# A change to a kernel

A Trainium2 kernel in raw Bass for eight cores. Each change is traced through the code before it is run; then its result is given, and at the end why.

## The inputs

From the reference program:

~~~python
kernel_name = 'mk_seq_postln_d1_jaxref_1024_683f3a'
def setup_inputs(seed: int = 0):
    np.random.seed(seed)
    _w = jnp.asarray
    def _L0_attn_setup():
        import jax, jax.numpy as jnp
        import numpy as np
        DIM = 1024
        NUM_HEADS = 16
        NUM_KV_HEADS = 2
        HEAD_DIM = DIM // NUM_HEADS
        REPEATS = NUM_HEADS // NUM_KV_HEADS
        WINDOW = 256
        HALF = WINDOW // 2
        BATCH, SEQ = (2, 2048)
        key = jax.random.key(seed)
        ks = jax.random.split(key, 9)
        sc = 1.0 / np.sqrt(DIM)
        return {'x': jax.random.normal(ks[0], (BATCH, SEQ, DIM), jnp.float32), 'Wq': jax.random.normal(ks[1], (DIM, NUM_HEADS * HEAD_DIM), jnp.float32) * sc, 'bq': jax.random.normal(ks[2], (NUM_HEADS * HEAD_DIM,), jnp.float32) * 0.01, 'Wk': jax.random.normal(ks[3], (DIM, NUM_KV_HEADS * HEAD_DIM), jnp.float32) * sc, 'bk': jax.random.normal(ks[4], (NUM_KV_HEADS * HEAD_DIM,), jnp.float32) * 0.01, 'Wv': jax.random.normal(ks[5], (DIM, NUM_KV_HEADS * HEAD_DIM), jnp.float32) * sc, 'bv': jax.random.normal(ks[6], (NUM_KV_HEADS * HEAD_DIM,), jnp.float32) * 0.01, 'Wo': jax.random.normal(ks[7], (DIM, DIM), jnp.float32) * sc, 'bo': jax.random.normal(ks[8], (DIM,), jnp.float32) * 0.01}
    _L0_attn_in = _L0_attn_setup()
    def _L0_ffn_setup():
        import jax, jax.numpy as jnp
        import numpy as np
        DIM = 1024
        def _reference_tuple_inner(x, W_r, W_k, W_v, mu_r, mu_k):
            B, T, C = x.shape
            x_prev = jnp.concatenate([jnp.zeros((B, 1, C), x.dtype), x[:, :-1, :]], axis=1)
            xr = mu_r * x + (1.0 - mu_r) * x_prev
            xk = mu_k * x + (1.0 - mu_k) * x_prev
            r = jax.nn.sigmoid(jnp.einsum('btc,dc->btd', xr, W_r))
            k = jnp.einsum('btc,dc->btd', xk, W_k)
            k_act = jnp.square(jax.nn.relu(k))
            out = r * jnp.einsum('btc,dc->btd', k_act, W_v)
            new_state = x[:, -1, :]
            return (out, new_state)
        key = jax.random.key(seed)
        ks = jax.random.split(key, 6)
        B, T, C = (8, 2048, DIM)
        x = jax.random.normal(ks[0], (B, T, C), dtype=jnp.float32)
        s = 1.0 / np.sqrt(C)
        W_r = jax.random.uniform(ks[1], (C, C), jnp.float32, -s, s)
        W_k = jax.random.uniform(ks[2], (C, C), jnp.float32, -s, s)
        W_v = jax.random.uniform(ks[3], (C, C), jnp.float32, -s, s)
        mu_r = jax.random.uniform(ks[4], (C,), jnp.float32)
        mu_k = jax.random.uniform(ks[5], (C,), jnp.float32)
        return {'x': x, 'W_r': W_r, 'W_k': W_k, 'W_v': W_v, 'mu_r': mu_r, 'mu_k': mu_k}
    _L0_ffn_in = _L0_ffn_setup()
    _d = {
        "L0_attn_x": _L0_attn_in["x"],
        "L0_attn_Wq": _L0_attn_in["Wq"],
        "L0_attn_bq": _L0_attn_in["bq"],
        "L0_attn_Wk": _L0_attn_in["Wk"],
        "L0_attn_bk": _L0_attn_in["bk"],
        "L0_attn_Wv": _L0_attn_in["Wv"],
        "L0_attn_bv": _L0_attn_in["bv"],
        "L0_attn_Wo": _L0_attn_in["Wo"],
        "L0_attn_bo": _L0_attn_in["bo"],
        "L0_ffn_W_r": _L0_ffn_in["W_r"],
        "L0_ffn_W_k": _L0_ffn_in["W_k"],
        "L0_ffn_W_v": _L0_ffn_in["W_v"],
        "L0_ffn_mu_r": _L0_ffn_in["mu_r"],
        "L0_ffn_mu_k": _L0_ffn_in["mu_k"],
    }
    _x0 = _d["L0_attn_x"]
    _d["L0_attn_x"] = jax.random.normal(jax.random.fold_in(jax.random.key(seed), 1), (4, 4096, 1024), dtype=_x0.dtype)
    del _x0
    return _d
~~~

## The kernel

This version passes the check below.

~~~python
import numpy as np
import concourse.bass as bass
import concourse.mybir as mybir
from concourse.bass_utils import run_bass_kernel_spmd
from contextlib import ExitStack
F32 = mybir.dt.float32
BF16 = mybir.dt.bfloat16
AF = mybir.ActivationFunctionType
ALU = mybir.AluOpType
D = 1024
KC = 8
B_ = 4
S = 4096
T = 2048
NT = 17
NB = 33
NKEY = 19
XC = 192 + T + 128
NP = 4 * NB
NH = 8
F0 = 54
FP = 14
NSLOT = F0 + FP * NH + 6
BIG = 1.0e30
XW = (512, 512, 512, 512, 320)
QLO = (128, 0, 0, 0, 0)
QHI = (512, 512, 512, 512, 192)
GSLOT = (None, 4, 20, 32, 44)
BT = 18
def plan_units():
    units, slot_units = [], {n: [] for n in range(-1, NSLOT)}
    def put(n, u):
        slot_units[n].append(len(units))
        units.append(u)
    put(-1, ("K", 0, 0))
    for dc in range(3):
        put(-1, ("q", 0, dc))
    todo = {0: [("q", 0, 3), ("q", 0, 4)], 1: [("q", 0, 5), ("q", 0, 6)], 2: [("q", 0, 7), ("V", 0, 0)]}
    todo.update({3: [("W", 0, 0)], 4: [("W", 0, 1)]})
    for g in range(1, 5):
        free = [n for n in range(GSLOT[g], NSLOT) if n not in (15, 16, 18, 19)]
        us = [("K", g, 0), ("V", g, 0), ("W", g, 0), ("W", g, 1)] + [("q", g, dc) for dc in range(8)]
        for n, u in zip(free, us):
            todo.setdefault(n, []).append(u)
    ffn = [("k", j) for j in range(4)] + [(a, t, nh) for a in "rv" for t in range(2) for nh in range(2)]
    for n in range(NSLOT):
        for u in todo.get(n, ()):
            put(n, u)
        tau, i = divmod(n - 10, 8)
        if 1 <= tau < NT and i in (0, 1):
            put(n, ("o", tau, i))
        if n in (15, 16):
            put(n, ("o", 0, n - 15))
        b, i = divmod(n - 2, 4)
        if 0 <= b < BT and n > 2:
            if n == 3:
                put(n, ("T", 0, 0))
            put(n, ("Tt"[i % 2], b, i // 2))
        h, f = divmod(n - F0, FP)
        if 0 <= h < NH and f < 12:
            u = ffn[f]
            put(n, ("k", h, u[1]) if u[0] == "k" else (u[0], 2 * h + u[1], u[2]))
    return units, slot_units
UNITS, SLOT = plan_units()
INDEX = {u: k for k, u in enumerate(UNITS)}
def plan_rows():
    used, sq1, y, sq2, fin = set(), [], [], [], []
    def place(n):
        while n in used and n < NP:
            n += 1
        used.add(n)
        return n
    tau = r = 0
    while tau < NT or r < 2 * NH:
        first = 17 if tau == 0 else 8 * tau + 12
        second = F0 + FP * (r // 2) + 11 + 2 * (r % 2)
        if r == 2 * NH or (tau < NT and first <= second):
            sq1.append(place(first))
            y.append(place(sq1[-1] + 2))
            tau += 1
        else:
            sq2.append(place(second))
            fin.append(place(sq2[-1] + 2))
            r += 1
    return sq1, y, sq2, fin
SQ1, YOUT, SQ2, FIN = plan_rows()
def plan_y():
    slots = {}
    for tau in range(NT):
        h = max(tau - 1, 0) // 2
        free = F0 + FP * (h - 1) - 9 if h >= 1 else 0
        slots.setdefault(max(YOUT[tau] + 1, free), []).append(tau)
    return slots
YT = plan_y()
BY_ACT = "KVqkrT"
ACT_COUNT, DVE_COUNT = [], []
for _u in UNITS:
    ACT_COUNT.append((ACT_COUNT[-1] if ACT_COUNT else 0) + (_u[0] in BY_ACT))
    DVE_COUNT.append((DVE_COUNT[-1] if DVE_COUNT else 0) + (_u[0] not in BY_ACT))
def build_nc():
    nc = bass.Bass("TRN2", target_bir_lowering=False)
    st = ExitStack()
    def dram(name, shape, kind="ExternalInput"):
        return nc.dram_tensor(name, shape, F32, kind=kind)
    def sb(name, shape, dt=BF16):
        return st.enter_context(nc.sbuf_tensor(name, shape, dt))
    def sem(name):
        return st.enter_context(nc.semaphore(name))
    xt_in = [dram("xt%d" % g, [4, 128, 2, XW[g]]) for g in range(5)]
    xres = dram("xres", [NT * 128, D])
    wq_in = dram("wq", [4, 128, KC, 256])
    wk_in = dram("wk", [128, KC, 128])
    wv_in = dram("wv", [128, KC, 128])
    wo_in = dram("wo", [KC, 128, D])
    wr_in = dram("wr", [KC, 128, D])
    wkf_in = dram("wkf", [KC, 128, D])
    wvf_in = dram("wvf", [KC, 128, D])
    cols_in = dram("cols", [128, 32])
    bo_in = dram("bo", [128, D])
    mask_in = dram("mask", [128, 2, 64])
    ident_in = dram("ident", [128, 256])
    out = dram("out", [T, D], "ExternalOutput")
    bufx = sb("bufx", [128, 2, KC, 512])
    bufq = sb("bufq", [128, KC, D])
    w16k = sb("w16k", [128, KC, 128])
    w16v = sb("w16v", [128, KC, 128])
    w16o = sb("w16o", [128, KC, D])
    w16r = sb("w16r", [128, KC, D])
    w16kf = sb("w16kf", [128, KC, D])
    w16vf = sb("w16vf", [128, KC, D])
    qy = sb("qy", [128, NT, 8, 128])
    k16 = sb("k16", [128, XC])
    vt = sb("vt", [128, 64 + XC + 64])
    v16 = sb("v16", [128, 2, NKEY, 128])
    p16 = sb("p16", [128, 2, 2, 2, 2, 320])
    pt = sb("pt", [128, 2, 2, 2, 5, 128])
    ao = sb("ao", [128, 2, 8, 128])
    zx = sb("zx", [128, 2, D], F32)
    yT = sb("yT", [128, 2, KC, 272])
    zb = sb("zb", [128, 2, D], F32)
    junk = sb("junk", [128, D])
    mask = sb("mask_s", [128, 2, 64])
    ident = sb("ident_s", [128, 256])
    cols = sb("cols_s", [128, 32], F32)
    bkm = sb("bkm", [128, 4], F32)
    nmax = sb("nmax", [128, 4, 2], F32)
    sall = sb("sall", [128, 2, 8], F32)
    rall = sb("rall", [128, 2, 8], F32)
    st1 = sb("st1", [128, 2, 12], F32)
    st2 = sb("st2", [128, 2, 12], F32)
    mhalf = sb("mhalf", [128, 1], F32)
    psc = st.enter_context(nc.psum_tensor("psc", [128, 4, 512], F32))
    po = st.enter_context(nc.psum_tensor("po", [128, 512], F32))
    pm = st.enter_context(nc.psum_tensor("pm", [128, 3, 512], F32))
    pm16 = pm[:, :, :].bitcast(BF16)
    xt = bufx
    krelu = vt[:, 0:1024].rearrange("p (a b) -> p a b", b=512)
    wq = [bufq[:, 2 * j:2 * j + 2, :].rearrange("p a (b c) -> p (a b) c", c=256) for j in range(4)]
    rows64, eye = ident[:, 0:128], ident[:, 128:256]
    qb = qy[:, :, :, :].rearrange("p t a b -> p (t a b)").rearrange("p (s a b) -> p s a b", a=8, b=64)
    xr = [bufx[:, 1 - h, 0:4, :].rearrange("p a (b c) -> p (a b) c", c=256) for h in range(2)]
    xk = [bufx[:, 1 - h, 4:8, :].rearrange("p a (b c) -> p (a b) c", c=256) for h in range(2)]
    kact = [bufq[:, 2 * h:2 * h + 2, :].rearrange("p a (b c) -> p (a b) c", c=256) for h in range(2)]
    th = [bufq[:, 4 + 2 * h:6 + 2 * h, :].bitcast(F32).rearrange("p a b -> p (a b)") for h in range(2)]
    bq_s, bk_s, bv_s = cols[:, 0:8], cols[:, 8:9], cols[:, 9:10]
    m_lo, m_hi = cols[:, 10:11], cols[:, 11:12]
    mur_s, muk_s = cols[:, 12:20], cols[:, 20:28]
    d_cols, d_mask, d_ident = sem("d_cols"), sem("d_mask"), sem("d_ident")
    d_bo = [sem("d_bo%d" % j) for j in range(2)]
    d_wk, d_wv, d_wo = sem("d_wk"), sem("d_wv"), sem("d_wo")
    d_wr, d_wkf, d_wvf = sem("d_wr"), sem("d_wkf"), sem("d_wvf")
    d_wq = [sem("d_wq%d" % j) for j in range(4)]
    d_xt = [sem("d_xt%d" % g) for g in range(5)]
    d_xres = [sem("d_xres%d" % j) for j in range(2)]
    d_out = [sem("d_out%d" % j) for j in range(2)]
    d_pt = [[sem("d_pt%d%d" % (r, j)) for j in range(2)] for r in range(2)]
    d_yT = [sem("d_yT%d" % j) for j in range(2)]
    s_qk, s_mm, s_av, s_lo = sem("s_qk"), sem("s_mm"), sem("s_av"), sem("s_lo")
    s_cst, s_mx, s_rc, s_nm = sem("s_cst"), sem("s_mx"), sem("s_rc"), sem("s_nm")
    s_ed, s_z2, s_pc, s_d, s_xk = sem("s_ed"), sem("s_z2"), sem("s_pc"), sem("s_d"), sem("s_xk")
    s_ka, s_xr = sem("s_ka"), sem("s_xr")
    s_ex, s_ea, s_ao, s_sq1 = sem("s_ex"), sem("s_ea"), sem("s_ao"), sem("s_sq1")
    s_y, s_sq2, s_o = sem("s_y"), sem("s_sq2"), sem("s_o")
    s_p, s_ln1, s_ln2 = sem("s_p"), sem("s_ln1"), sem("s_ln2")
    def key_group(b):
        return min((64 * b + 319) // 512, 4)
    def value_group(b):
        return min((b // 2 + 2 + b % 2) // 4, 4)
    def tensor(e):
        def qk(n):
            b, j = divmod(n, 4)
            if j == 0:
                e.wait_ge(s_ea, ACT_COUNT[INDEX[("K", key_group(b), 0)]])
            if b % 8 == 6 or b == 0:
                e.wait_ge(s_ea, ACT_COUNT[INDEX[("q", (b + 2) // 8, 2 * j + 1)]])
            if n >= 2:
                e.wait_ge(s_ex, n - 1)
            for g in range(2):
                e.matmul(psc[:, 2 * (n % 2) + g, 0:320],
                         qb[64 * g:64 * g + 64, b + 1, 2 * j:2 * j + 2, :],
                         k16[64 * g:64 * g + 64, 64 * b:64 * b + 320],
                         start=True, stop=False)
            for g in range(2):
                edges = psc[:, 2 * (n % 2) + g, 0:320].rearrange("p (c w) -> p c w", w=64)[:, 0:5:4, :]
                mm = e.matmul(edges, rows64[64 * g:64 * g + 64, :], mask[64 * g:64 * g + 64, :, :],
                              start=False, stop=True)
            mm.then_inc(s_qk, 1)
        def unit(u):
            kind, a, b = UNITS[u]
            bank = u % 3
            if u >= 3:
                if UNITS[u - 3][0] in BY_ACT:
                    e.wait_ge(s_ea, ACT_COUNT[u - 3])
                else:
                    e.wait_ge(s_ed, DVE_COUNT[u - 3])
            if kind in "Tt":
                g = "Tt".index(kind)
                if kind == "T":
                    e.wait_ge(s_nm, 2 * a + b + 1)
                src = p16[:, a % 2, b, g, :, :].rearrange("p s w -> p (s w)")
                for c in range(5):
                    mm = e.transpose(pm16[:, bank, 128 * c:128 * c + 128], src[:, 128 * c:128 * c + 128], eye)
            elif kind == "W":
                e.wait_ge(s_ea, ACT_COUNT[INDEX[("V", a, 0)]])
                if a == 0:
                    e.wait_ge(s_cst, 1)
                for c in range(-(-XW[a] // 128)):
                    lo = 512 * a + 64 - 64 * b + 128 * c
                    mm = e.transpose(pm16[:, bank, 128 * c:128 * c + 128], vt[:, lo:lo + 128], eye)
            elif kind in "KV":
                w, w_sem = (w16k, d_wk) if kind == "K" else (w16v, d_wv)
                if kind == "K":
                    e.wait_ge(d_xt[a], 64)
                if a == 0:
                    e.wait_ge(w_sem, 16)
                for kc in range(KC):
                    mm = e.matmul(pm[:, bank, 0:XW[a]], w[:, kc, :], xt[:, a % 2, kc, 0:XW[a]],
                                  start=(kc == 0), stop=(kc == KC - 1))
            elif kind == "q":
                if a == 0 and b % 2 == 0:
                    e.wait_ge(d_wq[b // 2], 16)
                for kc in range(KC):
                    mm = e.matmul(pm[:, bank, 0:QHI[a] - QLO[a]],
                                  wq[b // 2][:, kc, 128 * (b % 2):128 * (b % 2) + 128],
                                  xt[:, a % 2, kc, QLO[a]:QHI[a]],
                                  start=(kc == 0), stop=(kc == KC - 1))
            elif kind == "o":
                if b == 0:
                    e.wait_ge(s_ao, 2 * a + 1)
                if a == 0 and b == 0:
                    e.wait_ge(s_cst, 1)
                if a == 0 and b == 0:
                    e.wait_ge(d_wo, 128)
                for kc in range(KC):
                    mm = e.matmul(pm[:, bank, :], ao[:, a % 2, kc, :], w16o[:, kc, 512 * b:512 * b + 512],
                                  start=(kc == 0), stop=(kc == KC - 1))
            elif kind == "k":
                if b == 0:
                    e.wait_ge(s_xk, 8 * a + 8)
                if a == 0 and b == 0:
                    e.wait_ge(d_wkf, 128)
                for j in range(2):
                    dc = 2 * b + j
                    for kc in range(KC):
                        mm = e.matmul(pm[:, bank, 256 * j:256 * j + 256],
                                      w16kf[:, kc, 128 * dc:128 * dc + 128],
                                      xk[a % 2][:, kc, :],
                                      start=(kc == 0), stop=(kc == KC - 1))
            elif kind == "r":
                if a % 2 == 0 and b == 0:
                    e.wait_ge(s_xr, 8 * (a // 2) + 8)
                if a == 0 and b == 0:
                    e.wait_ge(d_wr, 128)
                for kc in range(KC):
                    mm = e.matmul(pm[:, bank, :],
                                  xr[(a // 2) % 2][:, kc, 128 * (a % 2):128 * (a % 2) + 128],
                                  w16r[:, kc, 512 * b:512 * b + 512],
                                  start=(kc == 0), stop=(kc == KC - 1))
            else:
                if a % 2 == 0 and b == 0:
                    e.wait_ge(s_ka, 4 * (a // 2) + 4)
                if a == 0 and b == 0:
                    e.wait_ge(d_wvf, 128)
                for kc in range(KC):
                    mm = e.matmul(pm[:, bank, :],
                                  kact[(a // 2) % 2][:, kc, 128 * (a % 2):128 * (a % 2) + 128],
                                  w16vf[:, kc, 512 * b:512 * b + 512],
                                  start=(kc == 0), stop=(kc == KC - 1))
            mm.then_inc(s_mm, 1)
        def av(b):
            r, k = b % 2, b // 2
            if b < BT:
                e.wait_ge(s_ea, ACT_COUNT[INDEX[("T", b, 1)]])
                e.wait_ge(s_ed, DVE_COUNT[INDEX[("t", b, 1)]])
            else:
                e.wait_ge(d_pt[r][0], 16 * ((b - BT) // 2 + 1))
                e.wait_ge(d_pt[r][1], 16 * ((b - BT) // 2 + 1))
            e.wait_ge(s_ed, DVE_COUNT[INDEX[("W", value_group(b), 1)]])
            if b >= 1:
                e.wait_ge(s_ao, b)
            even = [(0, 64, 2, k + r + 2), (0, 128, 0, k + r), (0, 128, 1, k + r + 1)]
            odd = [(0, 128, 3, k + 1), (0, 128, 4, k + 2), (64, 128, 2, k)]
            for kind, parts in enumerate((even, odd)):
                for m, (lo, hi, c, vc) in enumerate(parts):
                    if lo == 64:
                        e.wait_ge(s_lo, b + 1)
                    for g in range(2):
                        mm = e.matmul(po[64 * g:64 * g + 64, :].rearrange("p (s k q) -> p k s q", k=2, q=128)[:, kind, :, :],
                                      v16[lo:hi, (b + kind) % 2, vc, 64 * g:64 * g + 64],
                                      pt[lo:hi, r, :, g, c, :],
                                      start=(m == 0), stop=(m == 2),
                                      tile_position=(lo, 64 * g), skip_group_check=True)
                    if hi == 64:
                        mm.then_inc(s_lo, 1)
            mm.then_inc(s_av, 1)
        for u in SLOT[-1]:
            unit(u)
        e.wait_ge(d_mask, 16)
        e.wait_ge(d_ident, 16)
        qk(0)
        for n in range(NSLOT):
            if n < 3:
                for u in SLOT[n]:
                    unit(u)
            if n + 1 < NP:
                qk(n + 1)
            if n >= 3:
                for u in SLOT[n]:
                    unit(u)
            b, i = divmod(n - 7, 4)
            if 0 <= b < NB and i == 0:
                av(b)
    def scalar(e):
        e.add_instruction(mybir.InstLoadActFuncSet(
            name=nc.get_next_instruction_name(), act_func_set_id=0, ins=[], outs=[]))
        def exp_step(n):
            b, j = divmod(n, 4)
            e.wait_ge(s_mx, n + 1)
            if 2 <= b < BT + 2 and j % 2 == 0:
                e.wait_ge(s_mm, INDEX[("t", b - 2, j // 2)] + 1)
            if b >= BT + 2 and j % 2 == 0:
                e.wait_ge(d_pt[b % 2][j // 2], 16 * ((b - BT) // 2))
            for g in range(2):
                a = e.activation(p16[:, b % 2, j // 2, g, j % 2, :], psc[:, 2 * (n % 2) + g, 0:320], AF.Exp,
                                 bias=nmax[:, n % 4, g:g + 1],
                                 accum_out=sall[:, b % 2, 2 * j + g:2 * j + g + 1])
            a.then_inc(s_ex, 1)
        def evac(u):
            kind, a, b = UNITS[u]
            if kind not in BY_ACT:
                return
            src = pm[:, u % 3, :]
            e.wait_ge(s_mm, u + 1)
            if kind == "T":
                if a >= 2:
                    e.wait_ge(s_av, a - 1)
                e.activation(pt[:, a % 2, b, 0, :, :], pm16[:, u % 3, 0:640].rearrange("p (c q) -> p c q", q=128),
                             AF.Copy).then_inc(s_ea, 1)
            elif kind in "KV":
                if a == 0 and kind == "K":
                    e.wait_ge(s_cst, 1)
                if kind == "K":
                    dst = k16[:, 512 * a:512 * a + XW[a]]
                else:
                    dst = vt[:, 64 + 512 * a:64 + 512 * a + XW[a]]
                bias = bk_s if kind == "K" else bv_s
                edge = bkm[:, 0:2] if kind == "K" else bkm[:, 2:4]
                if a == 0:
                    e.activation(dst[:, 0:192], src[:, 0:192], AF.Identity, bias=edge[:, 0:1])
                    e.activation(dst[:, 192:512], src[:, 192:512], AF.Identity,
                                 bias=bias).then_inc(s_ea, 1)
                elif a == 4:
                    e.activation(dst[:, 0:192], src[:, 0:192], AF.Identity, bias=bias)
                    e.activation(dst[:, 192:320], src[:, 192:320], AF.Identity,
                                 bias=edge[:, 1:2]).then_inc(s_ea, 1)
                else:
                    e.activation(dst, src, AF.Identity, bias=bias).then_inc(s_ea, 1)
            elif kind == "q":
                w = QHI[a] - QLO[a]
                b0 = (512 * a + QLO[a] - 128) // 64
                e.activation(qb[:, b0 + 1:b0 + 1 + w // 64, b, :],
                             src[:, 0:w].rearrange("p (t c) -> p t c", c=64),
                             AF.Identity, bias=bq_s[:, b:b + 1]).then_inc(s_ea, 1)
            elif kind == "k":
                if a == 0 and b == 0:
                    e.wait_ge(s_mm, INDEX[("W", 1, 1)] + 1)
                if 4 * a + b >= 2:
                    e.wait_ge(s_ka, 4 * a + b - 1)
                e.activation(krelu[:, b % 2, :], src, AF.Relu).then_inc(s_ea, 1)
            else:
                if a >= 2 and b == 0:
                    e.wait_ge(s_ed, DVE_COUNT[INDEX[("v", a - 2, 1)]])
                e.activation(th[a % 2][:, 512 * b:512 * b + 512], src, AF.Tanh,
                             scale=0.5).then_inc(s_ea, 1)
        def ao_out(b):
            tau, half = divmod(b + 1, 2)
            e.wait_ge(s_av, b + 1)
            if tau >= 2 and half == 0:
                e.wait_ge(s_mm, INDEX[("o", tau - 2, 1)] + 1)
            e.activation(ao[:, tau % 2, :, 64 * half:64 * half + 64],
                         po[:, :].rearrange("p (a q) -> p a q", q=64), AF.Copy).then_inc(s_ao, 1)
        def square(u):
            kind, a, b = UNITS[u]
            if kind != "k":
                return
            e.wait_ge(s_ea, ACT_COUNT[u])
            if a >= 2 and b == 0:
                e.wait_ge(s_mm, INDEX[("v", 2 * (a - 2) + 1, 1)] + 1)
            e.activation(kact[a % 2][:, 2 * b:2 * b + 2, :],
                         krelu[:, b % 2, :].rearrange("p (a b) -> p a b", b=256),
                         AF.Square).then_inc(s_ka, 1)
        def squares_1(tau):
            before = sum(1 for m in SQ2 if m < SQ1[tau])
            e.wait_ge(s_ed, DVE_COUNT[INDEX[("o", tau, 1)]])
            if tau >= 1:
                e.wait_ge(s_sq1, tau)
            if before >= 1:
                e.wait_ge(s_sq2, before)
            if tau >= 2:
                e.wait_ge(s_ln1, tau - 1)
            e.activation(junk[:, :], zx[:, tau % 2, :], AF.Square,
                         accum_out=st1[:, tau % 2, 2:3]).then_inc(s_sq1, 1)
        def rows_y(tau):
            e.wait_ge(s_ln1, tau + 1)
            e.activation(qy[:, tau, :, :].rearrange("p a b -> p (a b)"), zx[:, tau % 2, :],
                         AF.Identity, scale=st1[:, tau % 2, 8:9],
                         bias=st1[:, tau % 2, 9:10]).then_inc(s_y, 1)
        def squares_2(r):
            before = sum(1 for m in SQ1 if m <= SQ2[r])
            e.wait_ge(s_z2, r + 1)
            e.wait_ge(s_sq1, before)
            if r >= 1:
                e.wait_ge(s_sq2, r)
            if r >= 2:
                e.wait_ge(s_ln2, r - 1)
            e.activation(junk[:, :], zb[:, r % 2, :], AF.Square,
                         accum_out=st2[:, r % 2, 2:3]).then_inc(s_sq2, 1)
        def rows_out(r):
            e.wait_ge(s_ln2, r + 1)
            e.activation(zb[:, r % 2, :], zb[:, r % 2, :], AF.Identity,
                         scale=st2[:, r % 2, 8:9], bias=st2[:, r % 2, 9:10]).then_inc(s_o, 1)
        for u in SLOT[-1]:
            evac(u)
        exp_step(0)
        for n in range(NSLOT):
            if n < 3:
                for u in SLOT[n]:
                    evac(u)
            if n + 1 < NP:
                exp_step(n + 1)
            for u in SLOT[n - 1]:
                square(u)
            b, i = divmod(n - 8, 4)
            if 0 <= b < NB and i == 0:
                ao_out(b)
            if n in SQ1:
                squares_1(SQ1.index(n))
            if n in YOUT:
                rows_y(YOUT.index(n))
            if n in SQ2:
                squares_2(SQ2.index(n))
            if n in FIN:
                rows_out(FIN.index(n))
            if n >= 3:
                for u in SLOT[n]:
                    evac(u)
    def vector(e):
        e.memset(vt[:, 0:64], 0.0)
        e.memset(vt[:, 64 + XC:128 + XC], 0.0)
        e.memset(ao[:, 0, :, 0:64], 0.0)
        e.memset(mhalf[:, :], -0.5)
        e.wait_ge(d_cols, 16)
        e.tensor_tensor(bkm[:, 0:1], bk_s, m_lo, ALU.mult)
        e.tensor_tensor(bkm[:, 1:2], bk_s, m_hi, ALU.mult)
        e.tensor_tensor(bkm[:, 2:3], bv_s, m_lo, ALU.mult)
        e.tensor_tensor(bkm[:, 3:4], bv_s, m_hi, ALU.mult).then_inc(s_cst, 1)
        def max_step(n):
            e.wait_ge(s_qk, n + 1)
            e.tensor_reduce(nmax[:, n % 4, :], psc[:, 2 * (n % 2):2 * (n % 2) + 2, 0:320],
                            mybir.AxisListType.X, ALU.max, negate=True).then_inc(s_mx, 1)
        def normalise(b, pair):
            e.wait_ge(s_ex, 4 * b + 2 * pair + 2)
            e.reciprocal(rall[:, b % 2, 4 * pair:4 * pair + 4],
                         sall[:, b % 2, 4 * pair:4 * pair + 4]).then_inc(s_rc, 1)
            e.wait_ge(s_rc, 2 * b + pair + 1)
            for j in range(2):
                for g in range(2):
                    part = p16[:, b % 2, pair, g, j, :]
                    r = 4 * pair + 2 * j + g
                    t = e.tensor_scalar(part, part, rall[:, b % 2, r:r + 1], None, ALU.mult)
            t.then_inc(s_nm, 1)
        def evac(u):
            kind, a, b = UNITS[u]
            if kind in BY_ACT:
                return
            src = pm[:, u % 3, :]
            e.wait_ge(s_mm, u + 1)
            if kind == "t":
                if a >= 2:
                    e.wait_ge(s_av, a - 1)
                e.tensor_copy(pt[:, a % 2, b, 1, :, :],
                              pm16[:, u % 3, 0:640].rearrange("p (c q) -> p c q", q=128)).then_inc(s_ed, 1)
            elif kind == "W":
                chunks = -(-XW[a] // 128)
                e.tensor_copy(v16[:, b, 4 * a:4 * a + chunks, :],
                              pm16[:, u % 3, 0:128 * chunks].rearrange("p (c q) -> p c q", q=128)).then_inc(s_ed, 1)
            elif kind == "o":
                z = zx[:, a % 2, 512 * b:512 * b + 512]
                if b == 0:
                    e.wait_ge(d_xres[a % 2], 16 * (a // 2 + 1))
                    if a >= 2:
                        e.wait_ge(s_ln1, a - 1)
                e.scalar_tensor_tensor(z, src, 1.0, z, ALU.mult, ALU.add,
                                       accum_out=st1[:, a % 2, b:b + 1]).then_inc(s_ed, 1)
            else:
                e.wait_ge(s_ea, ACT_COUNT[INDEX[("r", a, b)]])
                if a >= 2 and b == 0:
                    e.wait_ge(d_out[a % 2], 16 * (a // 2))
                e.scalar_tensor_tensor(zb[:, a % 2, 512 * b:512 * b + 512],
                                       th[a % 2][:, 512 * b:512 * b + 512], 1.0, src,
                                       ALU.add, ALU.mult).then_inc(s_ed, 1)
        def second_sum(r):
            e.wait_ge(s_ed, DVE_COUNT[INDEX[("v", r, 1)]])
            if r >= 2:
                e.wait_ge(s_ln2, r - 1)
            e.scalar_tensor_tensor(zb[:, r % 2, :], zb[:, r % 2, :], 0.5,
                                   qy[:, r + 1, :, :].rearrange("p a b -> p (a b)"),
                                   ALU.mult, ALU.add,
                                   accum_out=st2[:, r % 2, 0:1]).then_inc(s_z2, 1)
        def shift_diff(h):
            par = h % 2
            e.wait_ge(d_yT[par], 16 * (2 * (h // 2) + 2 + par))
            if h == 0:
                e.wait_ge(d_yT[1], 16)
            if h < 2:
                e.wait_ge(s_mm, INDEX[("q", 3 + h, 7)] + 1)
            e.tensor_copy(yT[:, par, :, 15:16], yT[:, 1 - par, :, 271:272]).then_inc(s_pc, 1)
            if h >= 2:
                e.wait_ge(s_mm, INDEX[("r", 2 * (h - 2) + 1, 1)] + 1)
            e.wait_ge(s_pc, h + 1)
            e.tensor_tensor(xr[par][:, :, :], yT[:, par, :, 16:272], yT[:, par, :, 15:271],
                            ALU.subtract).then_inc(s_d, 1)
        def mix_k(h, c):
            par = h % 2
            if c == 0:
                e.wait_ge(s_d, h + 1)
            e.scalar_tensor_tensor(xk[par][:, c, :], xr[par][:, c, :], muk_s[:, c:c + 1],
                                   yT[:, par, c, 15:271], ALU.mult, ALU.add).then_inc(s_xk, 1)
        def mix_r(h, c):
            par = h % 2
            e.scalar_tensor_tensor(xr[par][:, c, :], xr[par][:, c, :], mur_s[:, c:c + 1],
                                   yT[:, par, c, 15:271], ALU.mult, ALU.add).then_inc(s_xr, 1)
        max_step(0)
        for n in range(NSLOT):
            if n + 1 < NP:
                max_step(n + 1)
            b, i = divmod(n - 1, 4)
            if 0 <= b < NB and i in (0, 2):
                normalise(b, i // 2)
            for u in SLOT[n - 1]:
                if UNITS[u][0] == "v" and UNITS[u][2] == 1:
                    second_sum(UNITS[u][1])
            h, c = divmod(n - F0 + 10, FP)
            if 0 <= h < NH and c < 8:
                if c == 0:
                    shift_diff(h)
                mix_k(h, c)
            h, i = divmod(n - F0 + 2, FP)
            if 0 <= h < NH and i < 6:
                for c in ((0, 1), (2, 3), (4,), (5,), (6,), (7,))[i]:
                    mix_r(h, c)
            for u in SLOT[n]:
                evac(u)
    def gpsimd(e):
        def x_piece(g, j):
            e.dma_start(xt[:, g % 2, 2 * j:2 * j + 2, 0:XW[g]], xt_in[g].ap()[j]).then_inc(d_xt[g], 16)
        def wq_piece(j):
            e.dma_start(wq[j], wq_in.ap()[j]).then_inc(d_wq[j], 16)
        def add_xres(tau):
            e.wait_ge(d_bo[tau % 2], 16 * (tau // 2 + 1))
            e.dma_start(zx[:, tau % 2, :], xres.ap()[128 * tau:128 * tau + 128, :],
                        accum_op=ALU.add).then_inc(d_xres[tau % 2], 16)
        def wo_piece(c):
            e.dma_start(w16o[:, c, :], wo_in.ap()[c]).then_inc(d_wo, 16)
        e.dma_start(w16k[:, :, :], wk_in.ap()).then_inc(d_wk, 16)
        for j in range(4):
            x_piece(0, j)
        e.wait_ge(d_wk, 16)
        wq_piece(0)
        e.dma_start(mask[:, :, :], mask_in.ap()).then_inc(d_mask, 16)
        e.dma_start(ident[:, :], ident_in.ap()).then_inc(d_ident, 16)
        wq_piece(1)
        e.wait_ge(d_xt[0], 64)
        wq_piece(2)
        e.wait_ge(d_wq[0], 16)
        wq_piece(3)
        e.wait_ge(d_wq[1], 16)
        e.dma_start(w16v[:, :, :], wv_in.ap()).then_inc(d_wv, 16)
        for j in range(4):
            x_piece(1, j)
        e.wait_ge(d_wq[2], 16)
        for c in range(2):
            wo_piece(c)
        e.wait_ge(d_wq[3], 16)
        for c in range(2, 5):
            wo_piece(c)
        e.wait_ge(d_xt[1], 64)
        for c in range(5, 8):
            wo_piece(c)
        for j in range(2):
            add_xres(j)
        def small(ins, s=s_p):
            nonlocal n_p
            n_p += 1
            ins.then_inc(s, 1)
            e.wait_ge(s_p, n_p)
        n_p = 0
        def layer_norm(stat, two, masked, done):
            total = stat[:, 0:1]
            if two:
                small(e.tensor_tensor(stat[:, 3:4], stat[:, 0:1], stat[:, 1:2], ALU.add))
                total = stat[:, 3:4]
            small(e.tensor_scalar(stat[:, 4:5], total, -1.0 / D, 0.0, ALU.mult, ALU.add))
            small(e.tensor_tensor(stat[:, 5:6], stat[:, 4:5], stat[:, 4:5], ALU.mult))
            small(e.tensor_scalar(stat[:, 6:7], stat[:, 2:3], 1.0 / D, 1e-5, ALU.mult, ALU.add))
            small(e.tensor_tensor(stat[:, 7:8], stat[:, 6:7], stat[:, 5:6], ALU.subtract))
            if masked:
                small(e.tensor_tensor(stat[:, 10:11], stat[:, 7:8], mhalf[:, :], ALU.pow))
                small(e.tensor_tensor(stat[:, 8:9], stat[:, 10:11], m_lo, ALU.mult))
            else:
                small(e.tensor_tensor(stat[:, 8:9], stat[:, 7:8], mhalf[:, :], ALU.pow))
            e.tensor_tensor(stat[:, 9:10], stat[:, 4:5], stat[:, 8:9], ALU.mult).then_inc(done, 1)
        e.wait_ge(s_cst, 1)
        for n in range(NSLOT):
            if n - 1 in SQ1:
                tau = SQ1.index(n - 1)
                e.wait_ge(s_sq1, tau + 1)
                layer_norm(st1[:, tau % 2, :], True, tau == 0, s_ln1)
            if n - 6 in YOUT[:NT - 2]:
                add_xres(YOUT.index(n - 6) + 2)
            piece = 3 * (n // 4 - 2) + n % 4 if n >= 8 and n % 4 < 3 else -1
            if 0 <= piece < 36:
                e.wait_ge(s_ex, n)
            if 0 <= piece < 4:
                if piece == 0:
                    e.wait_ge(s_mm, INDEX[("q", 0, 7)] + 1)
                x_piece(2, piece)
            if 4 <= piece < 9:
                e.dma_start(w16kf[:, piece - 4, :], wkf_in.ap()[piece - 4]).then_inc(d_wkf, 16)
            if 9 <= piece < 13:
                if piece == 9:
                    e.wait_ge(s_mm, INDEX[("q", 1, 7)] + 1)
                x_piece(3, piece - 9)
            if 13 <= piece < 16:
                e.dma_start(w16kf[:, piece - 8, :], wkf_in.ap()[piece - 8]).then_inc(d_wkf, 16)
            if 16 <= piece < 19:
                e.dma_start(w16r[:, piece - 16, :], wr_in.ap()[piece - 16]).then_inc(d_wr, 16)
            if 19 <= piece < 23:
                if piece == 19:
                    e.wait_ge(s_mm, INDEX[("q", 2, 7)] + 1)
                x_piece(4, piece - 19)
            if 23 <= piece < 28:
                e.dma_start(w16r[:, piece - 20, :], wr_in.ap()[piece - 20]).then_inc(d_wr, 16)
            if 28 <= piece < 36:
                e.dma_start(w16vf[:, piece - 28, :], wvf_in.ap()[piece - 28]).then_inc(d_wvf, 16)
            if n - 1 in SQ2:
                r = SQ2.index(n - 1)
                e.wait_ge(s_sq2, r + 1)
                layer_norm(st2[:, r % 2, :], False, False, s_ln2)
    def sync(e):
        e.dma_start(cols[:, :], cols_in.ap()).then_inc(d_cols, 16)
        e.wait_ge(d_xt[1], 64)
        for j in range(2):
            e.dma_start(zx[:, j, :], bo_in.ap()).then_inc(d_bo[j], 16)
        def p_transpose(b, pair):
            r = b % 2
            e.wait_ge(s_nm, 2 * b + pair + 1)
            e.wait_ge(s_av, b - 1)
            if b >= BT + 2:
                e.wait_ge(d_pt[r][pair], 16 * ((b - BT) // 2))
            e.dma_start(pt[:, r, pair, :, :, :].rearrange("p g c q -> p (g c) q"),
                        p16[:, r, pair, :, :, :].rearrange("p g s w -> p (g s w)"),
                        transpose=True).then_inc(d_pt[r][pair], 16)
        def y_transpose(tau, par, col, before):
            e.wait_ge(s_y, tau + 1)
            if before >= 1:
                e.wait_ge(d_yT[par], 16 * before)
            e.dma_start(yT[:, par, :, 16 + col:144 + col], qy[:, tau, :, :],
                        transpose=True).then_inc(d_yT[par], 16)
        for n in range(NSLOT):
            b, j = divmod(n - 1, 4)
            if BT <= b < NB and j in (0, 2):
                p_transpose(b, j // 2)
            for tau in YT.get(n, ()):
                if tau == 0:
                    y_transpose(0, 1, 128, 0)
                    continue
                h, half = divmod(tau - 1, 2)
                par = h % 2
                if half == 0 and h >= 1:
                    e.wait_ge(s_pc, h)
                y_transpose(tau, par, 128 * half, 2 * (h // 2) + par + half)
            if n - 1 in YOUT[:NT - 2]:
                tau = YOUT.index(n - 1)
                e.wait_ge(s_y, tau + 1)
                e.dma_start(zx[:, tau % 2, :], bo_in.ap()).then_inc(d_bo[tau % 2], 16)
            if n - 1 in FIN:
                r = FIN.index(n - 1)
                e.wait_ge(s_o, r + 1)
                if r >= 2:
                    e.wait_ge(d_out[r % 2], 16 * (r // 2))
                e.dma_start(out.ap()[128 * r:128 * r + 128, :], zb[:, r % 2, :]) \
                    .then_inc(d_out[r % 2], 16)
        e.wait_ge(d_out[0], 16 * NH)
        e.wait_ge(d_out[1], 16 * NH)
    with nc.Block() as block:
        @block.sync
        def _(e):
            sync(e)
        @block.gpsimd
        def _(e):
            gpsimd(e)
        @block.tensor
        def _(e):
            tensor(e)
        @block.scalar
        def _(e):
            scalar(e)
        @block.vector
        def _(e):
            vector(e)
    st.close()
    nc.finalize()
    return nc
_NC_CACHE = None
def _get_nc():
    global _NC_CACHE
    if _NC_CACHE is None:
        _NC_CACHE = build_nc()
    return _NC_CACHE
def _by_chunks(w):
    return np.ascontiguousarray(w.reshape(KC, 128, w.shape[1]))
def _rows_first(w):
    n = w.shape[1]
    return np.ascontiguousarray(w.reshape(KC, 128, n).transpose(1, 0, 2))
def _host_inputs(L0_attn_x, L0_attn_Wq, L0_attn_bq, L0_attn_Wk, L0_attn_bk,
                 L0_attn_Wv, L0_attn_bv, L0_attn_Wo, L0_attn_bo,
                 L0_ffn_W_r, L0_ffn_W_k, L0_ffn_W_v, L0_ffn_mu_r, L0_ffn_mu_k):
    x = np.ascontiguousarray(np.asarray(L0_attn_x, dtype=np.float32))
    heads = np.array([h for i in range(8) for h in (i, 8 + i)])
    order = (heads[:, None] * 64 + np.arange(64)[None, :]).reshape(-1)
    wq = _rows_first(np.asarray(L0_attn_Wq, np.float32)[:, order])
    r = np.arange(128)[:, None] % 64
    w = np.arange(64)[None, :]
    mask = np.stack([np.where(w >= r, 0.0, -BIG), np.where(w < r, 0.0, -BIG)], 1).astype(np.float32)
    shared = dict(
        wq=np.ascontiguousarray(wq.reshape(128, KC, 4, 256).transpose(2, 0, 1, 3)),
        wk=_rows_first(np.asarray(L0_attn_Wk, np.float32)),
        wv=_rows_first(np.asarray(L0_attn_Wv, np.float32)),
        wo=_by_chunks(np.asarray(L0_attn_Wo, np.float32)[order, :]),
        wr=_by_chunks(np.asarray(L0_ffn_W_r, np.float32).T),
        wkf=_by_chunks(np.asarray(L0_ffn_W_k, np.float32).T),
        wvf=_by_chunks(np.asarray(L0_ffn_W_v, np.float32).T),
        bo=np.ascontiguousarray(np.tile(np.asarray(L0_attn_bo, np.float32).reshape(1, D), (128, 1))),
        mask=mask,
        ident=np.concatenate([np.tile(np.eye(64, dtype=np.float32), (2, 2)),
                              np.eye(128, dtype=np.float32)], 1),
    )
    bq = np.asarray(L0_attn_bq, np.float32)[order].reshape(8, 128).T
    in_maps = []
    for core in range(8):
        b, h = divmod(core, 2)
        t0 = h * T
        lo = t0 - 192
        xp = np.zeros((XC, D), dtype=np.float32)
        s_lo, s_hi = max(lo, 0), min(lo + XC, S)
        xp[s_lo - lo:s_hi - lo, :] = x[b, s_lo:s_hi, :]
        xT = np.ascontiguousarray(xp.T).reshape(KC, 128, XC).transpose(1, 0, 2)
        cols = np.zeros((128, 32), dtype=np.float32)
        cols[:, 0:8] = bq
        cols[:, 8] = np.asarray(L0_attn_bk, np.float32)
        cols[:, 9] = np.asarray(L0_attn_bv, np.float32)
        cols[:, 10] = 0.0 if h == 0 else 1.0
        cols[:, 11] = 1.0 if h == 0 else 0.0
        cols[:, 12:20] = np.asarray(L0_ffn_mu_r, np.float32).reshape(8, 128).T
        cols[:, 20:28] = np.asarray(L0_ffn_mu_k, np.float32).reshape(8, 128).T
        m = dict(shared)
        for g in range(5):
            xg = xT[:, :, 512 * g:512 * g + XW[g]].reshape(128, 4, 2, XW[g])
            m["xt%d" % g] = np.ascontiguousarray(xg.transpose(1, 0, 2, 3))
        m["xres"] = np.ascontiguousarray(xp[64:64 + NT * 128, :])
        m["cols"] = cols
        in_maps.append(m)
    return in_maps
def kernel(**inputs):
    in_maps = _host_inputs(**inputs)
    nc = _get_nc()
    res = run_bass_kernel_spmd(nc, in_maps, core_ids=list(range(8)))
    full = np.empty((B_, S, D), dtype=np.float32)
    for core in range(8):
        b, h = divmod(core, 2)
        full[b, h * T:(h + 1) * T, :] = np.asarray(res.results[core]["out"])
    return full
~~~

## The check

Each version is built for the chip and then run in the instruction-level simulator with its race detector on. The run must end, and the outputs must be finite and agree with the reference within bounds. A version can fail by a data race, a semaphore race, a deadlock, NaN or inf, wrong values, a read of memory that it has not written, or a refusal by the build. The simulator fills memory that was never written with NaN and refuses most reads of bytes that still belong to an earlier tile.

## Change 1, to the kernel above

~~~diff
--- before.py
+++ after.py
@@ -546,10 +546,6 @@
                 e.wait_ge(s_d, h + 1)
             e.scalar_tensor_tensor(xk[par][:, c, :], xr[par][:, c, :], muk_s[:, c:c + 1],
                                    yT[:, par, c, 15:271], ALU.mult, ALU.add).then_inc(s_xk, 1)
-        def mix_r(h, c):
-            par = h % 2
-            e.scalar_tensor_tensor(xr[par][:, c, :], xr[par][:, c, :], mur_s[:, c:c + 1],
-                                   yT[:, par, c, 15:271], ALU.mult, ALU.add).then_inc(s_xr, 1)
         max_step(0)
         for n in range(NSLOT):
             if n + 1 < NP:
@@ -565,10 +561,6 @@
                 if c == 0:
                     shift_diff(h)
                 mix_k(h, c)
-            h, i = divmod(n - F0 + 2, FP)
-            if 0 <= h < NH and i < 6:
-                for c in ((0, 1), (2, 3), (4,), (5,), (6,), (7,))[i]:
-                    mix_r(h, c)
             for u in SLOT[n]:
                 evac(u)
     def gpsimd(e):
@@ -630,6 +622,11 @@
             else:
                 small(e.tensor_tensor(stat[:, 8:9], stat[:, 7:8], mhalf[:, :], ALU.pow))
             e.tensor_tensor(stat[:, 9:10], stat[:, 4:5], stat[:, 8:9], ALU.mult).then_inc(done, 1)
+        def mix_r(h, c):
+            par = h % 2
+            e.wait_ge(s_xk, 8 * h + c + 1)
+            e.scalar_tensor_tensor(xr[par][:, c, :], xr[par][:, c, :], mur_s[:, c:c + 1],
+                                   yT[:, par, c, 15:271], ALU.mult, ALU.add).then_inc(s_xr, 1)
         e.wait_ge(s_cst, 1)
         for n in range(NSLOT):
             if n - 1 in SQ1:
@@ -663,6 +660,9 @@
                 e.dma_start(w16r[:, piece - 20, :], wr_in.ap()[piece - 20]).then_inc(d_wr, 16)
             if 28 <= piece < 36:
                 e.dma_start(w16vf[:, piece - 28, :], wvf_in.ap()[piece - 28]).then_inc(d_wvf, 16)
+            h, c = divmod(n - F0 + 6, FP)
+            if 0 <= h < NH and c < 8:
+                mix_r(h, c)
             if n - 1 in SQ2:
                 r = SQ2.index(n - 1)
                 e.wait_ge(s_sq2, r + 1)
@@ -699,6 +699,8 @@
                 par = h % 2
                 if half == 0 and h >= 1:
                     e.wait_ge(s_pc, h)
+                if half == 0 and h >= 2:
+                    e.wait_ge(s_xr, 8 * h - 8)
                 y_transpose(tau, par, 128 * half, 2 * (h // 2) + par + half)
             if n - 1 in YOUT[:NT - 2]:
                 tau = YOUT.index(n - 1)
~~~

### Trace

1. Hunks in order.
 - Hunk 1 removes the vector definition of `mix_r`, which read `xr[par]`, `mur_s` and `yT`, and incremented `s_xr`.
 - Hunk 2 removes its calls in vector slots F0-2+14h to F0+3+14h.
 - Hunk 3 defines `mix_r` in `gpsimd` with a wait on `s_xk`.
 - Hunk 4 calls it at slots F0-6+14h+c, for c from 0 to 7.
 - Hunk 5 adds a `sync` wait on `s_xr` before the first `yT` transpose of a half with h >= 2.

2. Input order. `mix_r(h,c)` does `e.wait_ge(s_xk, 8 * h + c + 1)`. Only `mix_k` increments `s_xk`, once per call, on vector, so the count 8h+c+1 names `mix_k(h,c)`. For h=0,c=0 it is 1; for h=3,c=4 it is 29; for h=7,c=7 it is 64. `mix_k` reads `xr[par][:, c, :]` before the in-place overwrite, and its completion is what is counted. The difference itself is covered because `mix_k` at c=0 waits `s_d >= h+1`. Column 15 is covered because `shift_diff` waits `s_pc >= h+1` before producing `s_d`, and the transposes by its `d_yT` wait. All of these reach gpsimd through `s_xk`.

3. Does gpsimd see `mur_s`? It lies in `cols`. The earlier gpsimd `e.wait_ge(s_cst, 1)` follows vector's `d_cols` wait, so the bytes are loaded.

4. Who may overwrite `yT[par]` while gpsimd reads 15:271? Formerly `s_pc >= h` sufficed because the old `mix_r(h-2)` preceded `shift_diff(h-1)` on vector. That cover is lost. The new line is `e.wait_ge(s_xr, 8 * h - 8)`. For h=2 it asks 8, all of `mix_r(0)`; for h=5 it asks 32, through `mix_r(3)`; for h=7 it asks 48, through `mix_r(5)`. The half=1 transpose comes later on the same issuing queue, so it is behind the same wait. With h=0 and h=1 there is no earlier mix on that parity; tau 0 writes `yT[1]` before any mix.

5. Vector also writes column 15 in `shift_diff(h)`: `e.tensor_copy(yT[:, par, :, 15:16], ...)`. Might this hit `mix_r(h-2)` on gpsimd? The copy sits behind `d_yT[par]` including half h's transposes, and those were issued only after `s_xr >= 8h-8`. The order holds transitively.

6. Next `xr[par]` write: `shift_diff(h)` waits `s_mm` for `("r", 2*(h-2)+1, 1)`. The r units of h-2 begin after `s_xr >= 8(h-2)+8`, so both gpsimd's write and the matmul read have finished. Tensor's wait asks 8, 16, ... 64, exactly the eight increments per half, from one engine.

7. GpSimd caution: the Trainium skill's GPSIMD page says consecutive Pool instructions are no barrier between cores. Each `mix_r` touches its own chunk c, and neighbours are the layer-norm statistics in `st1`/`st2`, disjoint bytes. No dependency arises between a `mix_r` and its neighbouring Pool instructions.

8. Could slots lock? gpsimd slot 48 (h=0,c=0) needs vector slot 44; `mix_r(0,7)` at 55 needs vector 51. That may delay `wvf` pieces, issued up to slot 54, but v units start at slot 62, and vector 51 needs none of them. r of h=0 starts at 58, after gpsimd 55. Middle, h=3: gpsimd 90 to 97, vector 86 to 93, r at 100.

9. Last half: `SQ1[16]` is near slot 140, with its layer norm on gpsimd at 141 and `YOUT[16]` near 142. `shift_diff(7)` at vector 142 waits for a transpose issued at sync 143 or so. gpsimd only blocks on it at 146, after its layer norm. Sync's new wait for h: transpose slot is at least 31+14h, while `mix_r(h-2)` ends at gpsimd slot 27+14h; the `add_xres` waits ahead of that need sync events at least five slots back. `("v")` evacuations and `s_ln2` also point backwards. No cycle appears.

10. Is the new operation legal on gpsimd? All operands are SBUF: bf16 `xr`, bf16 `yT`, an fp32 `[128,1]` pointer and bf16 output, none in PSUM, which Pool cannot reach. All start at partition 0. The passing code uses `tensor_tensor` and `tensor_scalar` there, but `scalar_tensor_tensor` is new to this engine, and the Trainium skill does not say whether Pool accepts it. This remains the only open doubt. Arithmetic and names (`mur_s`, `xr`, `yT`) are unchanged and in scope, and no buffer grows.

11. Weighing: the riskiest access is gpsimd's late read of `yT[par]` against the next transpose, closed by `e.wait_ge(s_xr, 8 * h - 8)`. The in-place write is closed by the `s_xk` wait. The expected outcome is a pass, with a build refusal of the instruction on Pool as the residual risk.

Verdict before the run: it passes the check (chance of passing: 83 in 100).

### Result

The version was refused by the build.

~~~text
ValueError: I-490: Engine Pool is invalid for TensorScalarPtr instruction. Must be DVE. A scalar_tensor_tensor runs only on the Vector engine (DVE), and the compiler refuses the program. Use nc.vector.scalar_tensor_tensor
  line 722, in build_nc: @block.gpsimd
  line 724, in _: gpsimd(e)
  line 665, in gpsimd: mix_r(h, c)
  line 628, in mix_r: e.scalar_tensor_tensor(xr[par][:, c, :], xr[par][:, c, :], mur_s[:, c:c + 1],
~~~

## Trying a fix

Step 10 holds the doubt that the message confirms: `mix_r` issues `scalar_tensor_tensor` from Pool, and the build refuses it, instruction I-490, as TensorScalarPtr. The repair keeps the mixing on gpsimd as `tensor_scalar` by `mur_s`, then `tensor_tensor` add of `yT`, with `small` ordering the first result before its reader.

~~~diff
--- before.py
+++ after.py
@@ -626,6 +626,7 @@
             par = h % 2
             e.wait_ge(s_xk, 8 * h + c + 1)
-            e.scalar_tensor_tensor(xr[par][:, c, :], xr[par][:, c, :], mur_s[:, c:c + 1],
-                                   yT[:, par, c, 15:271], ALU.mult, ALU.add).then_inc(s_xr, 1)
+            small(e.tensor_scalar(xr[par][:, c, :], xr[par][:, c, :], mur_s[:, c:c + 1], None, ALU.mult))
+            e.tensor_tensor(xr[par][:, c, :], xr[par][:, c, :], yT[:, par, c, 15:271],
+                            ALU.add).then_inc(s_xr, 1)
         e.wait_ge(s_cst, 1)
         for n in range(NSLOT):
~~~

Pool already runs `tensor_scalar` and `tensor_tensor` in `layer_norm`. `small` keeps `s_p` and `n_p` in step, and `s_xr` still rises eight times per half, after the last read of `yT`. The product is now rounded to bf16 once more, a small error. The main risk is that Pool refuses a pointer scalar in `tensor_scalar`, since the printed Pool calls use immediates; a pass is more likely. Chance of passing: 82 in 100.

The patched version passed the check.

The run confirms that Pool accepts `tensor_scalar` with the pointer scalar `mur_s`, so the refusal that the forecast named as its main risk did not come, and that the results stay within bounds; it was not run on a chip. The patch cures the fault and keeps the mixing on gpsimd. It gives up the fused form: Pool now waits between multiply and add, and the product is rounded to bf16 once more.

## Why change 1 failed

The rule that decides the case comes from the build message: `scalar_tensor_tensor` is an instruction of the vector engine alone, whatever its operands. The passing run bounds the rule: Pool takes `tensor_scalar` with a `[128, 1]` pointer and `tensor_tensor`, so the pointer is not what is refused. Before the change these lines were safe because `mix_r` stood in `vector`, where the same call with the same operands builds.

On a chip. The build refuses this version, so no program exists and nothing reaches a chip.

The trace in hindsight. Step 11 went wrong, in its forecast. Step 10 had the right place, "`scalar_tensor_tensor` is new to this engine", but left the question open, and step 11 kept it as a "residual risk" behind an expected pass. Legal memory and start partitions cannot stand in for legality of the instruction. The printed code gave a warning: the compute calls in the passing `gpsimd` are `tensor_tensor` or `tensor_scalar`, while every `scalar_tensor_tensor` stands in `vector`. That pattern is evidence, not proof; the rule itself had to be known.

The ordering argument of steps 2, 4, 5, 6 and 8 holds. The waits 8, 32 and 48 follow from `8 * h - 8`, `mix_r(0, c)` falls on slots 48 to 55, and the r units of half 0 start at 58. The patched version keeps these waits and slots, and its clean run agrees with them. Step 7's absence of a dependency between neighbouring Pool instructions held for the single instruction; the patched version creates one and closes it with `small`.

To carry over. When a compute call moves from the vector block to gpsimd, check that Pool accepts that very instruction, apart from its operands' memory and alignment: here `scalar_tensor_tensor` is refused on Pool, while `tensor_scalar` with a `[128, 1]` pointer followed by `tensor_tensor` builds.
